# Token recurrence, eight-head attention and routed clipped feed-forward over four units

A Trainium2 kernel in raw Bass, and a series of changes to it. Each change is traced through the code, then its result is given.

The kernel runs four units through three stages, token recurrence (T), attention with routing (A) and expert feed-forward (F), and each step works on up to three units at once. Five engine programs walk the same `plan` list of pieces through `run`, and each executes only the pieces in its own dictionary. Matmul results go through four PSUM slots: the tensor engine waits on `free` and signals `full`, and the scalar or vector engine reads the slot and signals `free`. Named semaphores such as `h2n`, `te` and `stack` order the SBUF buffers, and `s_first`, `s_const`, `s_zero` and `s_hot` order the start-up loads and fills. The sync engine spills the q and k parts to DRAM, reloads them stacked into `qs` and `ks`, and stores the output.

## The inputs

The reference program's inputs, by name, type and shape:

~~~text
x: float32 [8, 256, 128]
L0_tok_Wf: float32 [128, 128]
L0_tok_bf: float32 [128]
L0_tok_Wi: float32 [128, 128]
L0_tok_bi: float32 [128]
L0_tok_Wh: float32 [128, 128]
L0_tok_bh: float32 [128]
L0_attn_q_w: float32 [128, 128]
L0_attn_kv_w: float32 [256, 128]
L0_ffn_gate_w: float32 [128, 16]
L0_ffn_gate_b: float32 [16]
L0_ffn_shared_w1: float32 [128, 192]
L0_ffn_shared_b1: float32 [192]
L0_ffn_shared_w2: float32 [96, 128]
L0_ffn_shared_b2: float32 [128]
L0_ffn_shared_act: float32 [5]
L0_ffn_expert_w1: float32 [16, 128, 192]
L0_ffn_expert_b1: float32 [16, 192]
L0_ffn_expert_w2: float32 [16, 96, 128]
L0_ffn_expert_b2: float32 [16, 128]
L0_ffn_expert_act: float32 [16, 5]
~~~

## The kernel

This version passes the check below. Parts that the changes do not touch are left out, as marked.

~~~python
from contextlib import ExitStack
import numpy as np
import concourse.bass as bass
from concourse import mybir
F32 = mybir.dt.float32
F32R = mybir.dt.float32r
ALU = mybir.AluOpType
ACT = mybir.ActivationFunctionType
AX_X = mybir.AxisListType.X
P = 128
B, T, D = 8, 256, 128
N = T + 1
W = N + 1
UNITS = B // 2
H, DH = 8, 16
PAIRS = H // 2
E, I = 16, 96
NE = E + 1
NF = -(-NE * I // P)
CH = 5
SCORE_SCALE = float(D) ** -0.5
EPS = 1e-5
SET_EXP_LN = 6
SET_EXP_TANH = 0
STEP = 3
LAST = slice(2 * W - 2 - STEP * (P - 1), 2 * W - 1, STEP)
ROWS = ((N - 1 - LAST.start) // STEP, P - 1)
CONSTS = {}
_at = 0
for _name, _n in (("wtok", 3 * P), ("btok", 3), ("cmat", P), ("omat", P), ("wq", P), ("wk", P), ("wv", P),
                  ("ident", P), ("ones32", 64), ("mask8", P), ("maskp", 2), ("hot", H), ("gate_w", E),
                  ("gate_b", E), ("rank", E), ("b2", P), ("par", 7 * NF)):
    CONSTS[_name] = (_at, _at + _n)
    _at += _n
NCONST = _at
NFIRST = CONSTS["wq"][0]
KR = 96
NSLOT = 4
NB = 3
NTE = 8
BURSTS = ((0, 4), (4, 8), (8, NF))
BURST_AT = {5: 0, 9: 1}
ROUTE = 5
def attention_pieces():
    st = lambda s: [("st", s, c, t) for c in range(2) for t in range(PAIRS)]
    mx = lambda s: [("max", s, c, t) for c in range(2) for t in range(PAIRS)]
    mixed = [p for pair in zip(mx(1), st(0)) for p in pair]
    return (mx(0) + [("mlast", 0)] + mx(1)[:2] + [("mtop", 0)] + mx(1)[2:3] + [("plast", 0)] + mx(1)[3:4] + st(0)[:4]
            + mixed[8:] + [("mlast", 1), ("pv", 0), ("mtop", 1), ("plast", 1), ("norm", 0)] + st(1)
            + [("pv", 1), ("norm", 1)])
def plan(f, a, t):
    LONG, EARLY = 9, 4
    attention = [("A", *p) for p in attention_pieces()] if a else []
    tokens = [("T", "token", k) for k in range(9)] if t else []
    both = lambda which: [x for x in (("A", which, 2), ("T", which, 1)) if (a if x[0] == "A" else t)]
    rest = {0: both("center"), 1: both("variance"), 2: both("scale") + [("T", "project")] * t + [("A", "gate")] * a}
    out = []
    if t and not f:
        out += tokens[:EARLY]
        tokens = [[x] for x in tokens[EARLY:]] + [[]] * EARLY
    else:
        tokens = [[x] for x in tokens]
    for beat in range(NF):
        if beat < LONG:
            here = attention[len(attention) * beat // LONG:len(attention) * (beat + 1) // LONG]
        else:
            here = rest.get(beat - LONG, [("A", "route", beat - LONG - 3)] * (a and beat - LONG >= 3))
        parts = 4 if beat < LONG else 1
        cut = [len(here) * n // parts for n in range(parts)] + [len(here)] * (5 - parts)
        quarter = [here[x:y] for x, y in zip(cut, cut[1:])]
        last = f and beat > 0
        out += [("F", "g", beat)] * f + quarter[0]
        out += [("F", "clip_up", beat - 1)] * last + quarter[1] + [("F", "u", beat)] * f
        out += [("F", "gated", beat - 1)] * last
        if f and beat - 1 in BURST_AT:
            out.append(("F", "add", BURST_AT[beat - 1]))
        out += quarter[2] + [("F", "cw", beat - 1)] * last + quarter[3] + [("F", "clip_gate", beat)] * f
        if beat < LONG and t:
            out += tokens[beat]
        if t and beat == LONG - 1:
            out.append(("T", "token", 9))
        if f and beat in BURST_AT:
            out.append(("F", "down", BURST_AT[beat]))
    route = [("A", "route", k) for k in range(NF - LONG - 3, ROUTE)] if a else []
    out += [("F", "clip_up", NF - 1), ("F", "gated", NF - 1)] * f + route[:1] + [("F", "cw", NF - 1)] * f
    out += [("A", "split")] * a + [("F", "down", len(BURSTS) - 1)] * f + route[1:]
    out += [("F", "add", len(BURSTS) - 1)] * f + [("A", "cwt"), ("A", "keep")] * a + [("F", "out")] * f
    return out
SLOTS_OF = {"g": ("g",), "u": ("u",), "cw": ("cw",), "max": ("max",), "mlast": ("mlast",), "plast": ("plast",),
            "st": ("st",), "pv": ("pv",), "center": ("cent",), "variance": ("var",), "scale": ("xc",), "project": ("q", "k", "v0", "v1"),
            "gate": ("gate",), "cwt": ("cwt",), "down": ("down",),
            "out": ("out",)}
def slot_uses(pieces):
    uses = []
    for _, piece, *numbers in pieces:
        names = ("zf", "zi", "zh") if (piece, numbers) == ("token", [0]) else SLOTS_OF.get(piece, ())
        uses += [(n, *numbers) if piece != "token" else (n,) for n in names]
    return uses
STEPS = {-2: (0, 0, 1), -1: (0, 1, 1), 0: (1, 1, 1), 2: (1, 1, 0), 3: (1, 0, 0)}
LOOPED = UNITS - 2
PLANS = {i: plan(*stages) for i, stages in STEPS.items()}
USES = {i: {name: n for n, name in enumerate(slot_uses(p))} for i, p in PLANS.items()}
assert len(USES[0]) % NSLOT == 0
BASE = {}
# ... lines 105 to 108 left out
class Step:
    def __init__(self, kind, i):
        self.kind, self.i = kind, i
        self.plan = PLANS[kind]
    def unit(self, stage):
        return self.i + {"F": 0, "A": 1, "T": 2}[stage]
    def use(self, name):
        n = BASE[self.kind] + USES[self.kind][name]
        before = n // NSLOT
        if self.kind == 0:
            before = self.i * (len(USES[0]) // NSLOT) + before
        return n % NSLOT, before
def build(nc, x_in, consts_in, sel_in, w1_in, w2_in, spill, out):
    ctx = ExitStack()
    with ctx:
        def sb(name, shape, dt=F32):
            return ctx.enter_context(nc.sbuf_tensor(name, shape, dt))
        def sem(name):
            return ctx.enter_context(nc.semaphore(name))
# ... lines 128 to 188 left out
        slot_mem = [ctx.enter_context(nc.psum_tensor(f"slot{i}", [P, 2, 512], F32)) for i in range(NSLOT)]
        def const(name):
            a, b = CONSTS[name]
            return cst[:, a:b]
# ... lines 193 to 195 left out
        UB, HA, GHI, GLO, UHI, ULO, WSC = range(7)
# ... lines 197 to 206 left out
        S = {n: sem("r_" + n) for n in names}
        block = ctx.enter_context(nc.Block())
        def ge(eng, name, value):
            if not isinstance(value, int) or value > 0:
                eng.wait_ge(S[name] if isinstance(name, str) else name, value)
        def slot(st, name):
            return slot_mem[st.use(name)[0]]
        def take(eng, st, name):
            i, before = st.use(name)
            ge(eng, free[i], before)
        def filled(eng, st, name):
            i, before = st.use(name)
            eng.wait_ge(full[i], before + 1)
        def released(eng, st, name):
            i, before = st.use(name)
            eng.wait_ge(free[i], before + 1)
        def fill(instr, st, name):
            instr.then_inc(full[st.use(name)[0]], 1)
        def release(instr, st, name):
            instr.then_inc(free[st.use(name)[0]], 1)
        def run(eng, pieces, unrolled=False):
            def step(kind, i):
                st = Step(kind, i)
                for stage, piece, *numbers in st.plan:
                    if piece in pieces:
                        pieces[piece](st, st.unit(stage), *numbers)
            step(-2, -2)
            step(-1, -1)
            if unrolled:
                for i in range(LOOPED):
                    step(0, i)
            else:
                with eng.Fori(0, LOOPED) as i:
                    step(0, i)
            step(LOOPED, LOOPED)
            step(LOOPED + 1, LOOPED + 1)
        x_units = x_in.rearrange("p (u s t) -> u p s t", u=UNITS, s=2)
        out_units = out.rearrange("(s u) n c -> u s n c", s=2)
        NSTACK = 9
        SMALL = 19
        SETUP = 10
        INIT = 4
        ZEROED = 7
        @block.sync
        def _(sp):
            sp.dma_start(xt[:, :, :], x_units[0]).then_inc(s_x, 16)
            sp.dma_start(cst[:, 0:NFIRST], consts_in[:, 0:NFIRST]).then_inc(s_first, 16)
            sp.dma_start(cst[:, NFIRST:], consts_in[:, NFIRST:]).then_inc(s_const, 16)
            sp.dma_start(w1_stage, w1_in).then_inc(s_w1, 16)
            sp.dma_start(sel_stage, sel_in).then_inc(s_sel, 16)
            sp.dma_start(w2[:, :, :], w2_in.rearrange("p (c n) -> p c n", n=P)).then_inc(s_w2, 16)
            def token(st, u, k):
                if k == 1 and u + 1 < UNITS:
                    released(sp, st, ("zh",))
                    sp.dma_start(xt[:, :, :], x_units[u + 1]).then_inc(s_x, 16)
            def project(st, u):
                for k, name in enumerate(("q", "k")):
                    ge(sp, name + "h", u + 1)
                    released(sp, st, (name,))
                    sp.dma_start(spill[u][2 * k:2 * k + 2].rearrange("k p s n -> p k s n"),
                                 (qhl, khl)[k][:, :, :, :].bitcast(F32)).then_inc(S["spill"], 16)
                if st.kind == -2:
                    sp.wait_ge(s_zero, 1)
                ge(sp, "h2n", 2 * u)
                sp.wait_ge(S["spill"], 32 * (u + 1))
                for r, src in enumerate((0, 1, 0)):
                    sp.dma_start(qs[32 * r:32 * r + 32, :, :, :].bitcast(F32),
                                 spill[u][src].rearrange("(t p) s n -> p s t n", p=32)).then_inc(S["stack"], 16)
                for r, src in enumerate((2, 2, 3)):
                    by_head = spill[u][src].rearrange("(t i p) s n -> i p s t n", i=2, p=16)
                    for i in range(2):
                        sp.dma_start(ks[32 * r + 16 * i:32 * r + 16 * i + 16, :, :, i, :].bitcast(F32), by_head[i])\
                          .then_inc(S["stack"], 16)
            def store(st, u):
                released(sp, st, ("out",))
                for s in range(2):
                    dst = out_units[u]
                    sp.dma_start(dst[s, 0:256, :].rearrange("(c p) n -> p c n", p=P), osb[:, 2 * s:2 * s + 2, :])\
                      .then_inc(s_out, 16)
                    sp.dma_start(dst[s, 256:257, :], osb[ROWS[s]:ROWS[s] + 1, 4, :]).then_inc(s_out, 16)
            run(sp, {"token": token, "project": project, "out": store}, unrolled=True)
            sp.wait_ge(s_out, 64 * UNITS + 1)
        @block.gpsimd
        def _(pool):
            pool.memset(one[:, :], 1.0).then_inc(s_init, 1)
            pool.memset(eps[:, :], EPS).then_inc(s_init, 1)
            pool.memset(rmax[:, :, 0:1], 0.0).then_inc(s_init, 1)
            pool.memset(h1[:, :, :], 0.5).then_inc(s_init, 1)
            pool.wait_ge(s_init, 4)
            pool.memset(credit[:, :], 1.0).then_inc(s_out, 1)
            pool.wait_ge(s_out, 1)
            pool.memset(vpad[:, :, :, :, :], 0.0).then_inc(s_clear, 1)
            g = nc.gpsimd
            def token(st, u, k):
                if k == 2:
                    ge(pool, "zmin", u + 1)
                    g.tensor_tensor(dlog, zmin[:, 1, :, :], zmin[:, 0, :, :], ALU.subtract).then_inc(S["dlog"], 1)
                    ge(pool, "ef", u + 1)
                    ge(pool, "dlog", u + 1)
                    g.tensor_tensor(wlog, dlog, zmin[:, 2, :, :], ALU.add).then_inc(S["wlog"], 1)
                    g.tensor_scalar(half[:, :, :], zabs[:, 0, :, :], 1.0, 0.5, ALU.add, ALU.mult).then_inc(S["half"], 1)
                elif k == 4:
                    ge(pool, "rmax", 2 * u + 2)
                    ge(pool, "es", u)
                    g.tensor_tensor(earg[:, 0, :, :], rmax[:, :, 0:T], rmax[:, :, 1:N], ALU.subtract).then_inc(S["dec"], 1)
                    g.tensor_tensor(earg[:, 1, :, :], wlog, rmax[:, :, 1:N], ALU.subtract).then_inc(S["trm"], 1)
                    ge(pool, "drel", u + 1)
                    g.tensor_tensor(earg[:, 2, :, :], dlog, drel[:, :, :], ALU.subtract).then_inc(S["rar"], 1)
                    g.tensor_tensor(fexp[:, :, :], rmax[:, :, 1:N], drel[:, :, :], ALU.subtract).then_inc(S["fin"], 1)
                elif k == 6:
                    ge(pool, "rfac", u + 1)
                    ge(pool, "gfac", u + 1)
                    g.tensor_tensor(gate[:, :, :], gate[:, :, :], half[:, :, :], ALU.mult).then_inc(S["rg"], 1)
                    ge(pool, "er", u + 1)
                    g.tensor_tensor(earg[:, 2, :, :], earg[:, 2, :, :], half[:, :, :], ALU.mult).then_inc(S["rr"], 1)
                    ge(pool, "rr", u + 1)
                    ge(pool, "eq", u + 1)
                    g.tensor_tensor(earg[:, 2, :, :], earg[:, 2, :, :], drel[:, :, :], ALU.add).then_inc(S["den"], 1)
            def cw_(st, u, c):
                ge(pool, "gg", NF * u + c + 1)
                released(pool, st, ("cw", c))
                if c >= NTE:
                    burst = next(b for b, (_, end) in enumerate(BURSTS) if end > c - NTE)
                    filled(pool, st, ("down", burst))
                g.tensor_tensor(te[:, c % NTE, :, :], tbuf[:, c % NB, :, :], ubuf[:, c % NB, :, :], ALU.mult)\
                    .then_inc(S["te"], 1)
            pool.wait_ge(s_clear, 1)
            run(pool, {"token": token, "cw": cw_})
        @block.scalar
        def _(act):
            a = nc.scalar.activation
            def tables(number):
                nc.scalar.add_instruction(mybir.InstLoadActFuncSet(
                    name=nc.get_next_instruction_name(), act_func_set_id=number, ins=[], outs=[]))
            def token(st, u, k):
                flat = lambda ap: ap.rearrange("p s t -> p (s t)")
                btok = const("btok")
                if k == 0:
                    ge(act, "h1", u)
                    for j, name in enumerate(("zf", "zi", "zh")):
                        filled(act, st, (name,))
                        release(a(flat(zs[:, j, :, :]), slot(st, (name,))[:, 0, :], ACT.Identity, bias=btok[:, j:j + 1]),
                                st, (name,))
                elif k == 1:
                    released(act, st, ("zi",))
                    a(zabs[:, :, :, :], zs[:, 0:2, :, :], ACT.Abs).then_inc(S["zabs"], 1)
                elif k == 2:
                    ge(act, "zabs", u + 1)
                    a(zabs[:, 0, :, :], zabs[:, 0, :, :], ACT.Exp, scale=-1.0).then_inc(S["ef"], 1)
                    a(zabs[:, 1, :, :], zabs[:, 1, :, :], ACT.Tanh, scale=0.5).then_inc(S["ti"], 1)
                    ge(act, "zmin", u + 1)
                    a(gate[:, :, :], zmin[:, 2, :, :], ACT.Tanh, scale=0.5).then_inc(S["tm"], 1)
                elif k == 3:
                    ge(act, "dlog", u + 1)
                    a(drel[:, :, :], dlog, ACT.Relu).then_inc(S["drel"], 1)
                elif k == 5:
# ... lines 363 to 367 left out
                    ge(act, "fin", u + 1)
                    a(drel[:, :, :], drel[:, :, :], ACT.Exp, scale=-1.0).then_inc(S["eq"], 1)
                    a(fexp[:, :, :], fexp[:, :, :], ACT.Exp).then_inc(S["efin"], 1)
            def center(st, u, which):
                stat = (stat1, stat2)[which - 1]
                filled(act, st, ("cent", which))
                release(a(stat[:, :, :], slot(st, ("cent", which))[:, :, 0:W], ACT.Square), st, ("cent", which))
            def variance(st, u, which):
# ... lines 376 to 380 left out
                released(act, st, ("var", which))
                a(stat[:, :, :], stat[:, :, :], ACT.Exp, scale=-0.5).then_inc(S[f"rs{which}"], 1)
                if st.kind == -2:
                    clamps()
                if which == 1 or st.kind == LOOPED:
                    tables(SET_EXP_TANH)
            def project(st, u):
                filled(act, st, ("q",))
                a(qh[:, :, :], slot(st, ("q",))[:, :, 0:W], ACT.Copy).then_inc(S["qh"], 1)
                filled(act, st, ("k",))
                a(kh[:, :, :], slot(st, ("k",))[:, :, 0:W], ACT.Copy).then_inc(S["kh"], 1)
                if st.kind == -2:
                    act.wait_ge(s_clear, 1)
                ge(act, "h2n", 2 * u)
                for s in range(2):
                    dst = vpad[:, s, :, :, :].rearrange("p c (j i) x -> p (c j) (i x)", i=2)
                    filled(act, st, (f"v{s}",))
                    src = slot(st, (f"v{s}",))[:, 0, 0:256].rearrange("p (cj i x) -> p cj i x", i=2, x=DH)
                    for i in range(2):
                        a(dst[:, :, 48 * i:48 * i + DH], src[:, :, i, :], ACT.Copy).then_inc(S["vpad"], 1)
                if st.kind == -2:
                    act.wait_ge(s_w1, 16)
                    a(w1h[:, :, :, :].rearrange("p k c n -> p (k c n)"), w1_stage, ACT.Copy).then_inc(s_seta, 1)
                    act.wait_ge(s_sel, 16)
                    a(sel[:, :, :].rearrange("p c n -> p (c n)"), sel_stage, ACT.Copy).then_inc(s_seta, 1)
            def mlast(st, u, s):
                name = ("mlast", s)
                filled(act, st, name)
                a(qs[KR:KR + H, s, :, 0:256], slot(st, name)[KR:KR + H, 1:2, 0:256].to_broadcast([H, PAIRS, 256]),
                  ACT.Copy, scale=-1.0).then_inc(S["nm"], 1)
            def plast(st, u, s):
                name = ("plast", s)
                filled(act, st, name)
                release(a(pl[:, s, :], slot(st, name)[:, 0, 0:W], ACT.Exp, scale=SCORE_SCALE), st, name)
            def st_(st, u, s, c, t):
# ... lines 416 to 424 left out
                release(a(pt[:, c, 2 * t:2 * t + 2, :], slot(st, name)[:, :, 0:W], ACT.Exp, scale=SCORE_SCALE), st, name)
            def split(st, u):
                released(act, st, ("xc", 2))
                if st.kind != -1:
                    filled(act, st, ("u", NF - 1))
                a(xh[:, :, :], xn2[:, :, :], ACT.Copy).then_inc(S["xh"], 1)
            def route(st, u, k):
                if k == ROUTE - 2:
                    ge(act, "gtop", u + 1)
                    a(gm[:, 5, :], gm[:, 4, :], ACT.Exp).then_inc(S["gexp"], 1)
            def cwt_(st, u):
                filled(act, st, ("cwt",))
                a(cwt[:, :, 0:256], slot(st, ("cwt",))[:, 0, :].rearrange("p (s t) -> p s t", s=2), ACT.Copy)
                release(a(cwt[:, :, 256], slot(st, ("cwt",))[:, 1, ROWS[0]:ROWS[1] + 1:ROWS[1] - ROWS[0]], ACT.Copy),
                        st, ("cwt",))
            def keep(st, u):
                if st.kind != -1:
                    released(act, st, ("down", len(BURSTS) - 1))
                a(h2[:, :, :], h2n[:, :, :], ACT.Copy).then_inc(S["h2"], 1)
            def gate_half(st, u, c):
                filled(act, st, ("g", c))
                if c >= NB:
                    ge(act, "gg", NF * u + c + 1 - NB)
                release(a(gbuf[:, c % NB, :, :], slot(st, ("g", c))[:, :, 0:W], ACT.Identity, bias=par[:, B1G, c:c + 1]),
                        st, ("g", c))
                if c:
                    tanh(u, c - 1)
            def up_half(st, u, c):
                filled(act, st, ("u", c))
                if c >= NB:
                    ge(act, "te", NF * u + c + 1 - NB)
                release(a(ubuf[:, c % NB, :, :], slot(st, ("u", c))[:, :, 0:W], ACT.Identity, bias=fpar[:, UB, c:c + 1]),
                        st, ("u", c))
                if c == NF - 1:
                    tanh(u, c)
            def tanh(u, c):
                ge(act, "gclip", NF * u + c + 1)
                if c >= NB:
                    ge(act, "te", NF * u + c + 1 - NB)
                a(tbuf[:, c % NB, :, :], gbuf[:, c % NB, :, :], ACT.Tanh, scale=fpar[:, HA, c:c + 1])\
                    .then_inc(S["th"], 1)
            def out_(st, u):
                filled(act, st, ("out",))
                ge(act, s_out, 64 * u + 1)
                for k in range(CH):
                    last = a(osb[:, k, :].rearrange("p (d h) -> p h d", h=H),
                             slot(st, ("out",))[:, k // 4, (k % 4) * P:(k % 4 + 1) * P].rearrange("p (h d) -> p h d", h=H),
                             ACT.Copy)
                release(last, st, ("out",))
            def clamps():
                raw = par[:, CLG:CLU + 1, :].rearrange("p k c -> p (k c)")
                act.wait_ge(s_const, 16)
                a(clt[:, 0, :], raw, ACT.Abs).then_inc(s_seta, 1)
                act.wait_ge(s_seta, 1)
                a(clt[:, 1, :], clt[:, 0, :], ACT.Exp, scale=-1.0).then_inc(s_seta, 1)
                act.wait_ge(s_seta, 2)
                a(clt[:, 2, :], clt[:, 1, :], ACT.Ln, bias=one[:, :]).then_inc(s_seta, 1)
            tables(SET_EXP_TANH)
            act.wait_ge(s_init, INIT)
            act.wait_ge(s_first, 16)
            run(act, {"token": token, "center": center, "variance": variance, "project": project, "mlast": mlast,
                      "plast": plast, "st": st_, "split": split, "route": route, "cwt": cwt_, "keep": keep,
                      "g": gate_half, "u": up_half, "out": out_})
        @block.vector
        def _(dve):
            v = nc.vector
            def token(st, u, k):
                if k == 1:
                    released(dve, st, ("zh",))
                    ge(dve, "wlog", u)
                    v.tensor_scalar(zmin[:, :, :, :], zs[:, :, :, :], 0.0, None, ALU.min).then_inc(S["zmin"], 1)
                    v.tensor_scalar(zpos[:, :, :], zs[:, 2, :, :], 0.0, 0.5, ALU.max, ALU.add).then_inc(S["zpos"], 1)
                elif k == 3:
                    ge(dve, "wlog", u + 1)
# ... lines 499 to 525 left out
                elif k == 9:
# ... lines 527 to 529 left out
                    v.tensor_tensor(h1[:, :, 1:N], earg[:, 2, :, :], state[:, :, :], ALU.mult).then_inc(S["h1"], 1)
            def scale(st, u, which):
                name = ("xc", which)
                ge(dve, f"rs{which}", u + 1)
                filled(dve, st, name)
                xn, stat = ((xn1, stat1), (xn2, stat2))[which - 1]
                release(v.tensor_tensor(xn[:, :, :], slot(st, name)[:, :, 0:W], stat[:, :, :], ALU.mult), st, name)
            def project(st, u):
                if st.kind == -2:
                    dve.wait_ge(s_const, 16)
                for name, hi, lo in (("q", qh, ql), ("k", kh, kl)):
                    filled(dve, st, (name,))
                    ge(dve, name + "h", u + 1)
                    release(v.tensor_tensor(lo[:, :, :], slot(st, (name,))[:, :, 0:W], hi[:, :, :].bitcast(F32),
                                            ALU.subtract), st, (name,))
                for s in range(2):
                    name = (f"v{s}",)
                    filled(dve, st, name)
                    ge(dve, "vpad", 4 * u + 2 * s + 2)
                    release(v.tensor_tensor(vlast[:, s, :], slot(st, name)[:, 0, 256:384], const("mask8"), ALU.mult),
                            st, name)
                if st.kind == -2:
                    v.tensor_copy(ks[KR:KR + H, :, :, :, :].rearrange("p s t i n -> p s (t i) n"),
                                  const("hot")[KR:KR + H, :].unsqueeze(1).unsqueeze(3).to_broadcast([H, 2, H, W]))\
                     .then_inc(s_hot, 1)
                    parameters()
            def last_position(u):
                ge(dve, "stack", 16 * NSTACK * (u + 1))
                for s in range(2):
                    dq = bq[:, s, :].rearrange("p (t x) -> p t x", x=130)[:, :, KR:KR + 2]
                    v.tensor_tensor(dq, qs[0:KR, s, :, 256:257].bitcast(F32).to_broadcast([KR, PAIRS, 2]),
                                    const("maskp")[0:KR, :].unsqueeze(1).to_broadcast([KR, PAIRS, 2]), ALU.mult)\
                        .then_inc(S["bq"], 1)
                    dk = bk[:, s, :].rearrange("p (t x) -> p t x", x=130)[:, :, 0:2]
                    v.tensor_copy(dk, ks[:, s, :, :, 256].bitcast(F32)).then_inc(S["bk"], 1)
            def max_(st, u, s, c, t):
                if (s, c, t) == (0, 0, 0):
                    last_position(u)
                name = ("max", s, c, t)
                filled(dve, st, name)
                release(v.tensor_reduce(mx[:, s, c, 2 * t:2 * t + 2], slot(st, name)[:, :, 0:N], AX_X, ALU.max), st, name)
            def mtop(st, u, s):
                name = ("mlast", s)
                filled(dve, st, name)
                ge(dve, "nm", 2 * u + s + 1)
                release(v.tensor_reduce(mxl[KR:KR + H, s:s + 1], slot(st, name)[KR:KR + H, 0, 0:N], AX_X, ALU.max), st, name)
                released(dve, st, name)
                v.tensor_scalar(qs[KR:KR + H, s, :, 256], mxl[KR:KR + H, s:s + 1].to_broadcast([H, PAIRS]), -1.0, None,
                                ALU.mult).then_inc(S["nml"], 1)
            def norm(st, u, s):
                name = ("pv", s)
                filled(dve, st, name)
                ge(dve, "h2n", 2 * u + s)
                v.reciprocal(rden[:, :], slot(st, name)[:, 1, 0:W]).then_inc(S["rden"], 1)
                ge(dve, "rden", 2 * u + s + 1)
                release(v.tensor_tensor(rden[:, :], slot(st, name)[:, 0, 0:W], rden[:, :], ALU.mult), st, name)
                released(dve, st, name)
                v.tensor_tensor(h2n[:, s, 0:N], rden[:, 0:N], h1[:, s, 0:N], ALU.add).then_inc(S["h2n"], 1)
            def wide(ap):
                return ap.unsqueeze(2).to_broadcast([P, CH, E])
            def gate_(st, u):
                filled(dve, st, ("gate",))
                release(v.tensor_tensor(gl[:, 0, :, :],
                                        slot(st, ("gate",))[:, 0, 0:CH * E].rearrange("p (k e) -> p k e", e=E),
                                        const("gate_b").unsqueeze(1).to_broadcast([P, CH, E]), ALU.add), st, ("gate",))
            def route(st, u, k):
                after = lambda n: ge(dve, "cwl", u * SMALL + n)
                done = lambda ins: ins.then_inc(S["cwl"], 1)
# ... lines 598 to 622 left out
                elif k == 4:
# ... lines 624 to 637 left out
                    done(v.tensor_tensor(cwp[:, :, 32:32 + NE], cw[:, :, :], cwp[:, :, 0:NE], ALU.subtract))
            def split(st, u):
                ge(dve, "xh", u + 1)
                v.tensor_tensor(xl[:, :, :], xn2[:, :, :], xh[:, :, :].bitcast(F32), ALU.subtract).then_inc(S["xl"], 1)
            def clip_gate(st, u, c):
                released(dve, st, ("g", c))
                p = c % NB
                v.tensor_scalar(gbuf[:, p, :, :], gbuf[:, p, :, :], fpar[:, GHI, c:c + 1], fpar[:, GLO, c:c + 1],
                                ALU.min, ALU.max).then_inc(S["gclip"], 1)
            def clip_up(st, u, c):
                released(dve, st, ("u", c))
                p = c % NB
                v.tensor_scalar(ubuf[:, p, :, :], ubuf[:, p, :, :], fpar[:, UHI, c:c + 1], fpar[:, ULO, c:c + 1],
                                ALU.min, ALU.max).then_inc(S["uclip"], 1)
            def gated(st, u, c):
                p = c % NB
                ge(dve, "th", NF * u + c + 1)
                v.scalar_tensor_tensor(tbuf[:, p, :, :], tbuf[:, p, :, :], 1.0, gbuf[:, p, :, :], ALU.add, ALU.mult)\
                    .then_inc(S["gg"], 1)
            def cw_(st, u, c):
                p = c % NB
                filled(dve, st, ("cw", c))
                ge(dve, "uclip", NF * u + c + 1)
                release(v.tensor_tensor(ubuf[:, p, :, :], slot(st, ("cw", c))[:, :, 0:W], ubuf[:, p, :, :], ALU.mult),
                        st, ("cw", c))
            def add(st, u, b):
                name = ("down", b)
                filled(dve, st, name)
                if b == 0:
                    ge(dve, "h2", u + 1)
                else:
                    released(dve, st, ("down", b - 1))
                last = b == len(BURSTS) - 1
                release(v.tensor_tensor((yo if last else h2)[:, :, :], slot(st, name)[:, :, 0:W], h2[:, :, :], ALU.add),
                        st, name)
            steps = [0]
            def then(ins):
                steps[0] += 1
                ins.then_inc(s_setd, 1)
                dve.wait_ge(s_setd, steps[0])
            def parameters():
                raw = par[:, CLG:CLU + 1, :].rearrange("p k c -> p (k c)")
                dve.wait_ge(s_seta, 3)
                then(v.scalar_tensor_tensor(clt[:, 0, :], raw, 0.0, clt[:, 2, :], ALU.max, ALU.add))
                cg, cu = clt[:, 0, 0:NF], clt[:, 0, NF:2 * NF]
                then(v.tensor_copy(fpar[:, GHI, :], cg))
                then(v.tensor_scalar(fpar[:, GLO, :], cg, -1.0, None, ALU.mult))
                then(v.tensor_tensor(fpar[:, UHI, :], par[:, SHIFT, :], cu, ALU.add))
                then(v.tensor_tensor(fpar[:, ULO, :], par[:, SHIFT, :], cu, ALU.subtract))
                then(v.tensor_tensor(fpar[:, UB, :], par[:, B1U, :], par[:, SHIFT, :], ALU.add))
                then(v.tensor_scalar(fpar[:, HA, :], par[:, ALPHA, :], 0.5, None, ALU.mult))
                then(v.tensor_scalar(fpar[:, WSC, :], par[:, GSCALE, :], 0.5, None, ALU.mult))
                dve.wait_ge(s_w2, 16)
                then(v.tensor_tensor(w2[:, :, :], w2[:, :, :], fpar[:, WSC, :].unsqueeze(2).to_broadcast([P, NF, P]),
                                     ALU.mult))
                dve.wait_ge(s_seta, 4)
                then(v.tensor_tensor(w1l[:, :, :, :].rearrange("p k c n -> p (k c n)"), w1_stage,
                                     w1h[:, :, :, :].rearrange("p k c n -> p (k c n)").bitcast(F32), ALU.subtract))
            for tile in (ks[0:KR, :, :, :, :], qs[KR:KR + H, :, :, N:W], bq[:, :, :], bk[:, :, :], cwt[:, :, N:W]):
                v.memset(tile.bitcast(F32), 0.0).then_inc(s_zero, 1)
            v.memset(h2n[:, :, N:W], 0.5).then_inc(s_zero, 1)
            v.memset(cwp[:, :, :], 0.0).then_inc(s_zero, 1)
            v.memset(cw[:, :, E:NE], 1.0)
            dve.wait_ge(s_first, 16)
            dve.wait_ge(s_init, INIT)
            run(dve, {"token": token, "scale": scale, "project": project, "max": max_, "mtop": mtop, "norm": norm,
                      "gate": gate_, "route": route, "split": split, "clip_gate": clip_gate, "clip_up": clip_up,
                      "gated": gated, "cw": cw_, "add": add})
        @block.tensor
        def _(pe):
            def mm(out_, lhsT, rhs, start=True, stop=True, **k):
                return nc.tensor.matmul(out_, lhsT, rhs, start=start, stop=stop, **k)
            def token(st, u, k):
                if k:
                    return
                pe.wait_ge(s_x, 16 * (u + 1))
                wtok = const("wtok").rearrange("p (k n) -> p k n", n=P)
                xall = xt[:, :, :].rearrange("p s t -> p (s t)")
                for j, name in enumerate(("zf", "zi", "zh")):
                    take(pe, st, (name,))
                    fill(mm(slot(st, (name,))[:, 0, :], wtok[:, j, :], xall), st, (name,))
            def centered(st, u, name, which):
                take(pe, st, name)
                ge(pe, ("h1", "h2n")[which - 1], (u + 1, 2 * u + 2)[which - 1])
                for s in range(2):
                    last = mm(slot(st, name)[:, s, 0:W], const("cmat"), (h1, h2n)[which - 1][:, s, :])
                fill(last, st, name)
            def center(st, u, which):
                centered(st, u, ("cent", which), which)
            def scale(st, u, which):
                centered(st, u, ("xc", which), which)
            def variance(st, u, which):
                name = ("var", which)
                take(pe, st, name)
                released(pe, st, ("cent", which))
                for s in range(2):
                    last = mm(slot(st, name)[:, s, 0:W], const("omat"), (stat1, stat2)[which - 1][:, s, :])
                fill(last, st, name)
            def project(st, u):
                if st.kind == -2:
                    pe.wait_ge(s_const, 16)
                released(pe, st, ("xc", 1))
                for name in ("q", "k"):
                    take(pe, st, (name,))
                    for s in range(2):
                        last = mm(slot(st, (name,))[:, s, 0:W], const("w" + name), xn1[:, s, :])
                    fill(last, st, (name,))
                for s in range(2):
                    name = (f"v{s}",)
                    take(pe, st, name)
                    for c in range(2):
                        mm(slot(st, name)[:, 0, c * P:(c + 1) * P], xn1[:, s, c * P:(c + 1) * P], const("wv"))
                    fill(mm(slot(st, name)[:, 0, 256:384], xn1[:, s, 256:257].to_broadcast([P, P]), const("wv")), st, name)
            def max_(st, u, s, c, t):
                name = ("max", s, c, t)
                if (s, c, t) == (0, 0, 0):
                    ge(pe, "stack", 16 * NSTACK * (u + 1))
                    if st.kind == -1:
                        pe.wait_ge(s_zero, ZEROED)
                        pe.wait_ge(s_hot, 1)
                take(pe, st, name)
                for i in range(2):
                    last = mm(slot(st, name)[:, i, 0:W], qs[0:KR, s, t, c * P:(c + 1) * P], ks[0:KR, 1 - s, t, i, :])
                fill(last, st, name)
            def mlast(st, u, s):
                name = ("mlast", s)
                take(pe, st, name)
                ge(pe, "bq", 2 * u + 2)
                for k in range(H):
                    t, i = divmod(k, 2)
                    mm(slot(st, name)[:, 0, 0:W], bq[:, s, t * P:(t + 1) * P], ks[0:KR, 1 - s, t, i, :],
                       start=(k == 0), stop=(k == H - 1))
                released(pe, st, ("max", s, 1, PAIRS - 1))
                for c in range(2):
                    last = mm(slot(st, name)[KR:KR + H, 1, c * P:(c + 1) * P], mx[:, s, c, :], ident)
                fill(last, st, name)
            def plast(st, u, s):
                name = ("plast", s)
                take(pe, st, name)
# ... lines 777 to 783 left out
            def st_(st, u, s, c, t):
                name = ("st", s, c, t)
                take(pe, st, name)
                for i in range(2):
                    last = mm(slot(st, name)[:, i, 0:W], ks[:, 1 - s, t, i, c * P:(c + 1) * P], qs[:, s, t, :])
                fill(last, st, name)
            def pv(st, u, s):
                name = ("pv", s)
                take(pe, st, name)
# ... lines 793 to 817 left out
            def cwt_(st, u):
                name = ("cwt",)
                take(pe, st, name)
                ge(pe, "cwl", SMALL * (u + 1))
                for k in range(CH):
                    last = nc.tensor.transpose(slot(st, name)[:, k // 4, (k % 4) * P:(k % 4 + 1) * P], cwp[:, k, :], ident)
                fill(last, st, name)
# ... lines 825 to 837 left out
            def gate_half(st, u, c):
                half_(st, u, c, 0)
            def up_half(st, u, c):
                half_(st, u, c, 1)
            def cw_(st, u, c):
                name = ("cw", c)
                take(pe, st, name)
                if c == 0:
                    pe.wait_ge(s_seta, 5)
                    ge(pe, "h2", u + 1)
                for s in range(2):
                    last = mm(slot(st, name)[:, s, 0:W], sel[:, c, :], cwt[:, s, :])
                fill(last, st, name)
            def down(st, u, b):
                name = ("down", b)
                take(pe, st, name)
                begin, end = BURSTS[b]
                if b == 0:
                    for s in range(2):
                        mm(slot(st, name)[:, s, 0:W], const("b2"), cwt[:, s, :].bitcast(F32), stop=False)
                for c in range(begin, end):
                    ge(pe, "te", NF * u + c + 1)
                    for s in range(2):
                        last = mm(slot(st, name)[:, s, 0:W], w2[:, c, :], te[:, c % NTE, s, :],
                                  start=(c == begin and b > 0), stop=(c == end - 1))
                fill(last, st, name)
            def out_(st, u):
                name = ("out",)
                take(pe, st, name)
                released(pe, st, ("down", len(BURSTS) - 1))
                for k in range(CH):
                    s, c = divmod(k, 2)
                    src = yo[:, s, c * P:(c + 1) * P] if k < 4 else yo[:, :, :].rearrange("p s t -> p (s t)")[:, LAST]
                    last = nc.tensor.transpose(slot(st, name)[:, k // 4, (k % 4) * P:(k % 4 + 1) * P], src, ident)
                fill(last, st, name)
            pe.wait_ge(s_first, 16)
            pe.wait_ge(s_init, INIT)
            run(pe, {"token": token, "center": center, "variance": variance, "scale": scale, "project": project, "max": max_,
                     "mlast": mlast, "plast": plast, "st": st_, "pv": pv, "gate": gate_, "cwt": cwt_, "g": gate_half,
                     "u": up_half, "cw": cw_, "down": down, "out": out_})
def layout(inputs):
    f = lambda n: np.asarray(inputs[n])
    j = np.arange(P)
    perm = (j % DH) * H + j // DH
    x = f("x")[[0, 4, 1, 5, 2, 6, 3, 7]].transpose(2, 0, 1).reshape(P, B * T)
    feats = NF * P
    expert_of = np.minimum(np.arange(feats) // I, NE)
    def per_feature(shared, expert):
        v = np.concatenate([np.asarray(expert).reshape(E), np.asarray(shared).reshape(1), np.zeros(1, np.float32)])
        return v[expert_of].reshape(NF, P).T
    def features(a):
        v = np.concatenate([a.reshape(-1), np.zeros(feats - NE * I, np.float32)])
        return v.reshape(NF, P).T
# ... lines 891 to 928 left out
def kernel(**inputs):
# ... lines 930 to 933 left out
    args = [nc.dram_tensor(k, a.shape, mybir.dt.from_np(a.dtype), kind="ExternalInput").ap() for k, a in arrays.items()]
    out = nc.dram_tensor("out", (B, N, D), F32, kind="ExternalOutput").ap()
    spill = nc.dram_tensor("spill", (UNITS, 4, P, 2, W), F32, kind="Internal").ap()
# ... lines 937 to 940 left out
~~~

## The check

Each version is built for the chip and then run in the instruction-level simulator with its race detector on. The run must end, and the outputs must be finite and agree with the reference within bounds. A version can fail by a data race (a PSUM bank conflict among them), a semaphore race, a deadlock, NaN or inf, wrong values, a read of memory that it has not written, or a refusal by the build. The simulator fills memory that was never written with NaN and refuses most reads of bytes that still belong to an earlier tile.

## Change 1, to the kernel above

~~~diff
--- before.py
+++ after.py
@@ -45,21 +45,18 @@
     st = lambda s: [("st", s, c, t) for c in range(2) for t in range(PAIRS)]
     mx = lambda s: [("max", s, c, t) for c in range(2) for t in range(PAIRS)]
     mixed = [p for pair in zip(mx(1), st(0)) for p in pair]
-    return (mx(0) + [("mlast", 0)] + mx(1)[:2] + [("mtop", 0)] + mx(1)[2:3] + [("plast", 0)] + mx(1)[3:4] + st(0)[:4]
-            + mixed[8:] + [("mlast", 1), ("pv", 0), ("mtop", 1), ("plast", 1), ("norm", 0)] + st(1)
-            + [("pv", 1), ("norm", 1)])
+    return (mx(0) + [("mlast", 0)] + mx(1)[:1] + [("plast", 0)] + mx(1)[1:2] + st(0)[:2] + mixed[4:] + [("mlast", 1)]
+            + [("pv", 0), ("norm", 0), ("plast", 1)] + st(1) + [("pv", 1), ("norm", 1)])
 def plan(f, a, t):
-    LONG, EARLY = 9, 4
+    LONG = 9
     attention = [("A", *p) for p in attention_pieces()] if a else []
     tokens = [("T", "token", k) for k in range(9)] if t else []
     both = lambda which: [x for x in (("A", which, 2), ("T", which, 1)) if (a if x[0] == "A" else t)]
     rest = {0: both("center"), 1: both("variance"), 2: both("scale") + [("T", "project")] * t + [("A", "gate")] * a}
     out = []
     if t and not f:
-        out += tokens[:EARLY]
-        tokens = [[x] for x in tokens[EARLY:]] + [[]] * EARLY
-    else:
-        tokens = [[x] for x in tokens]
+        out += tokens
+        tokens = []
     for beat in range(NF):
         if beat < LONG:
             here = attention[len(attention) * beat // LONG:len(attention) * (beat + 1) // LONG]
@@ -68,23 +65,20 @@
         parts = 4 if beat < LONG else 1
         cut = [len(here) * n // parts for n in range(parts)] + [len(here)] * (5 - parts)
         quarter = [here[x:y] for x, y in zip(cut, cut[1:])]
-        last = f and beat > 0
         out += [("F", "g", beat)] * f + quarter[0]
-        out += [("F", "clip_up", beat - 1)] * last + quarter[1] + [("F", "u", beat)] * f
-        out += [("F", "gated", beat - 1)] * last
-        if f and beat - 1 in BURST_AT:
-            out.append(("F", "add", BURST_AT[beat - 1]))
-        out += quarter[2] + [("F", "cw", beat - 1)] * last + quarter[3] + [("F", "clip_gate", beat)] * f
-        if beat < LONG and t:
-            out += tokens[beat]
+        out += [("F", "clip_up", beat - 1)] * (f and beat > 0) + quarter[1] + [("F", "u", beat)] * f
+        out += [("F", "gated", beat - 1)] * (f and beat > 0) + quarter[2]
+        out += [("F", "cw", beat - 1)] * (f and beat > 0) + quarter[3] + [("F", "clip_gate", beat)] * f
+        if beat < LONG:
+            out += tokens[beat:beat + 1]
         if t and beat == LONG - 1:
             out.append(("T", "token", 9))
         if f and beat in BURST_AT:
             out.append(("F", "down", BURST_AT[beat]))
     route = [("A", "route", k) for k in range(NF - LONG - 3, ROUTE)] if a else []
     out += [("F", "clip_up", NF - 1), ("F", "gated", NF - 1)] * f + route[:1] + [("F", "cw", NF - 1)] * f
-    out += [("A", "split")] * a + [("F", "down", len(BURSTS) - 1)] * f + route[1:]
-    out += [("F", "add", len(BURSTS) - 1)] * f + [("A", "cwt"), ("A", "keep")] * a + [("F", "out")] * f
+    out += [("A", "split")] * a + route[1:] + [("F", "down", len(BURSTS) - 1)] * f
+    out += [("A", "cwt"), ("A", "keep")] * a + [("F", "out")] * f
     return out
 SLOTS_OF = {"g": ("g",), "u": ("u",), "cw": ("cw",), "max": ("max",), "mlast": ("mlast",), "plast": ("plast",),
             "st": ("st",), "pv": ("pv",), "center": ("cent",), "variance": ("var",), "scale": ("xc",), "project": ("q", "k", "v0", "v1"),
@@ -568,7 +562,7 @@
                 name = ("max", s, c, t)
                 filled(dve, st, name)
                 release(v.tensor_reduce(mx[:, s, c, 2 * t:2 * t + 2], slot(st, name)[:, :, 0:N], AX_X, ALU.max), st, name)
-            def mtop(st, u, s):
+            def mlast(st, u, s):
                 name = ("mlast", s)
                 filled(dve, st, name)
                 ge(dve, "nm", 2 * u + s + 1)
@@ -579,7 +573,6 @@
             def norm(st, u, s):
                 name = ("pv", s)
                 filled(dve, st, name)
-                ge(dve, "h2n", 2 * u + s)
                 v.reciprocal(rden[:, :], slot(st, name)[:, 1, 0:W]).then_inc(S["rden"], 1)
                 ge(dve, "rden", 2 * u + s + 1)
                 release(v.tensor_tensor(rden[:, :], slot(st, name)[:, 0, 0:W], rden[:, :], ALU.mult), st, name)
@@ -660,7 +653,7 @@
                 ge(dve, "uclip", NF * u + c + 1)
                 release(v.tensor_tensor(ubuf[:, p, :, :], slot(st, ("cw", c))[:, :, 0:W], ubuf[:, p, :, :], ALU.mult),
                         st, ("cw", c))
-            def add(st, u, b):
+            def down(st, u, b):
                 name = ("down", b)
                 filled(dve, st, name)
                 if b == 0:
@@ -700,9 +693,9 @@
             v.memset(cw[:, :, E:NE], 1.0)
             dve.wait_ge(s_first, 16)
             dve.wait_ge(s_init, INIT)
-            run(dve, {"token": token, "scale": scale, "project": project, "max": max_, "mtop": mtop, "norm": norm,
+            run(dve, {"token": token, "scale": scale, "project": project, "max": max_, "mlast": mlast, "norm": norm,
                       "gate": gate_, "route": route, "split": split, "clip_gate": clip_gate, "clip_up": clip_up,
-                      "gated": gated, "cw": cw_, "add": add})
+                      "gated": gated, "cw": cw_, "down": down})
         @block.tensor
         def _(pe):
             def mm(out_, lhsT, rhs, start=True, stop=True, **k):
~~~

The change reorders the attention, token and burst pieces, folds the vector engine's `mtop` and `add` into `mlast` and `down`, and drops the `h2n` wait in `norm`. Two things are to be checked: whether each engine's `full` and `free` waits can be met in the new `plan` order, and whether the `reciprocal` into `rden` is ordered after the preceding `h2n` add's read of `rden`.

All engines walk one `plan`, so a wait can be met when its signalling piece stands earlier in the list, or in the same piece without a circle inside it. `mtop` and `add` are no keys of `SLOTS_OF`, so the slot uses keep their number. `mlast` needs the last `max` release, which stands earlier. `down` 0, 1 and 2 need `te` of chunks up to 3, 7 and 12; `cw` of chunk c stands in beat c + 1, that of chunk 12 after the last beat, each ahead of the burst that needs it. These waits can be met.

In `norm` the slot release rides on the multiply. The add after it reads `rden[:, 0:N]` and signals only `h2n`. In step -1, `plan(0, 1, 1)`, only `plast`, `st` and `pv` pieces stand between `("norm", 0)` and `("norm", 1)`, and the vector dictionary has none of them. The next vector instruction is therefore the `reciprocal` over all 258 columns of `rden`.

Its `filled` waits for the matmuls of `("pv", 1)`, and nothing in `norm` waits for the add. The Trainium skill's VectorE page denies that DRAIN is a data fence but measures only stale reads; this overwrite after a read breaks the detector's ordering rule.

Verdict: it fails with a data race.

Result: the version failed with a data race.

~~~text
RaceCondition: Single-core race (core 0)
WRITE(rden) without proper synchronization with prior op READ(rden) which is DVE instruction #76, but this WRITE is only synchronized with DVE instructions through #75.
Prior Instruction I-1350 : DVE TensorTensor wait:S[psum_free0]>=11 out=[dt.float32@h2n_set:[[516, 128], [1, 257]]] in=[dt.float32@rden_set:[[258, 128], [1, 257]], dt.float32@h1_set:[[516, 128], [1, 257]]] op=AluOpType.add  update:S[r_h2n]++1
Current Instruction I-1352 : DVE Reciprocal wait:S[psum_full2]>=13 out=[dt.float32@rden_set:[[258, 128], [1, 258]]] in=[dt.float32@slot2_set+512:[[1024, 128], [1, 258]]]  update:S[r_rden]++1
~~~

## Change 2, to the kernel above

~~~diff
--- before.py
+++ after.py
@@ -45,21 +45,18 @@
     st = lambda s: [("st", s, c, t) for c in range(2) for t in range(PAIRS)]
     mx = lambda s: [("max", s, c, t) for c in range(2) for t in range(PAIRS)]
     mixed = [p for pair in zip(mx(1), st(0)) for p in pair]
-    return (mx(0) + [("mlast", 0)] + mx(1)[:2] + [("mtop", 0)] + mx(1)[2:3] + [("plast", 0)] + mx(1)[3:4] + st(0)[:4]
-            + mixed[8:] + [("mlast", 1), ("pv", 0), ("mtop", 1), ("plast", 1), ("norm", 0)] + st(1)
-            + [("pv", 1), ("norm", 1)])
+    return (mx(0) + [("mlast", 0)] + mx(1)[:1] + [("plast", 0)] + mx(1)[1:2] + st(0)[:2] + mixed[4:] + [("mlast", 1)]
+            + [("pv", 0), ("norm", 0), ("plast", 1)] + st(1) + [("pv", 1), ("norm", 1)])
 def plan(f, a, t):
-    LONG, EARLY = 9, 4
+    LONG = 9
     attention = [("A", *p) for p in attention_pieces()] if a else []
     tokens = [("T", "token", k) for k in range(9)] if t else []
     both = lambda which: [x for x in (("A", which, 2), ("T", which, 1)) if (a if x[0] == "A" else t)]
     rest = {0: both("center"), 1: both("variance"), 2: both("scale") + [("T", "project")] * t + [("A", "gate")] * a}
     out = []
     if t and not f:
-        out += tokens[:EARLY]
-        tokens = [[x] for x in tokens[EARLY:]] + [[]] * EARLY
-    else:
-        tokens = [[x] for x in tokens]
+        out += tokens
+        tokens = []
     for beat in range(NF):
         if beat < LONG:
             here = attention[len(attention) * beat // LONG:len(attention) * (beat + 1) // LONG]
@@ -68,23 +65,20 @@
         parts = 4 if beat < LONG else 1
         cut = [len(here) * n // parts for n in range(parts)] + [len(here)] * (5 - parts)
         quarter = [here[x:y] for x, y in zip(cut, cut[1:])]
-        last = f and beat > 0
         out += [("F", "g", beat)] * f + quarter[0]
-        out += [("F", "clip_up", beat - 1)] * last + quarter[1] + [("F", "u", beat)] * f
-        out += [("F", "gated", beat - 1)] * last
-        if f and beat - 1 in BURST_AT:
-            out.append(("F", "add", BURST_AT[beat - 1]))
-        out += quarter[2] + [("F", "cw", beat - 1)] * last + quarter[3] + [("F", "clip_gate", beat)] * f
-        if beat < LONG and t:
-            out += tokens[beat]
+        out += [("F", "clip_up", beat - 1)] * (f and beat > 0) + quarter[1] + [("F", "u", beat)] * f
+        out += [("F", "gated", beat - 1)] * (f and beat > 0) + quarter[2]
+        out += [("F", "cw", beat - 1)] * (f and beat > 0) + quarter[3] + [("F", "clip_gate", beat)] * f
+        if beat < LONG:
+            out += tokens[beat:beat + 1]
         if t and beat == LONG - 1:
             out.append(("T", "token", 9))
         if f and beat in BURST_AT:
             out.append(("F", "down", BURST_AT[beat]))
     route = [("A", "route", k) for k in range(NF - LONG - 3, ROUTE)] if a else []
     out += [("F", "clip_up", NF - 1), ("F", "gated", NF - 1)] * f + route[:1] + [("F", "cw", NF - 1)] * f
-    out += [("A", "split")] * a + [("F", "down", len(BURSTS) - 1)] * f + route[1:]
-    out += [("F", "add", len(BURSTS) - 1)] * f + [("A", "cwt"), ("A", "keep")] * a + [("F", "out")] * f
+    out += [("A", "split")] * a + route[1:] + [("F", "down", len(BURSTS) - 1)] * f
+    out += [("A", "cwt"), ("A", "keep")] * a + [("F", "out")] * f
     return out
 SLOTS_OF = {"g": ("g",), "u": ("u",), "cw": ("cw",), "max": ("max",), "mlast": ("mlast",), "plast": ("plast",),
             "st": ("st",), "pv": ("pv",), "center": ("cent",), "variance": ("var",), "scale": ("xc",), "project": ("q", "k", "v0", "v1"),
@@ -568,7 +562,7 @@
                 name = ("max", s, c, t)
                 filled(dve, st, name)
                 release(v.tensor_reduce(mx[:, s, c, 2 * t:2 * t + 2], slot(st, name)[:, :, 0:N], AX_X, ALU.max), st, name)
-            def mtop(st, u, s):
+            def mlast(st, u, s):
                 name = ("mlast", s)
                 filled(dve, st, name)
                 ge(dve, "nm", 2 * u + s + 1)
@@ -660,7 +654,7 @@
                 ge(dve, "uclip", NF * u + c + 1)
                 release(v.tensor_tensor(ubuf[:, p, :, :], slot(st, ("cw", c))[:, :, 0:W], ubuf[:, p, :, :], ALU.mult),
                         st, ("cw", c))
-            def add(st, u, b):
+            def down(st, u, b):
                 name = ("down", b)
                 filled(dve, st, name)
                 if b == 0:
@@ -700,9 +694,9 @@
             v.memset(cw[:, :, E:NE], 1.0)
             dve.wait_ge(s_first, 16)
             dve.wait_ge(s_init, INIT)
-            run(dve, {"token": token, "scale": scale, "project": project, "max": max_, "mtop": mtop, "norm": norm,
+            run(dve, {"token": token, "scale": scale, "project": project, "max": max_, "mlast": mlast, "norm": norm,
                       "gate": gate_, "route": route, "split": split, "clip_gate": clip_gate, "clip_up": clip_up,
-                      "gated": gated, "cw": cw_, "add": add})
+                      "gated": gated, "cw": cw_, "down": down})
         @block.tensor
         def _(pe):
             def mm(out_, lhsT, rhs, start=True, stop=True, **k):
@@ -734,8 +728,6 @@
                     last = mm(slot(st, name)[:, s, 0:W], const("omat"), (stat1, stat2)[which - 1][:, s, :])
                 fill(last, st, name)
             def project(st, u):
-                if st.kind == -2:
-                    pe.wait_ge(s_const, 16)
                 released(pe, st, ("xc", 1))
                 for name in ("q", "k"):
                     take(pe, st, (name,))
@@ -752,9 +744,6 @@
                 name = ("max", s, c, t)
                 if (s, c, t) == (0, 0, 0):
                     ge(pe, "stack", 16 * NSTACK * (u + 1))
-                    if st.kind == -1:
-                        pe.wait_ge(s_zero, ZEROED)
-                        pe.wait_ge(s_hot, 1)
                 take(pe, st, name)
                 for i in range(2):
                     last = mm(slot(st, name)[:, i, 0:W], qs[0:KR, s, t, c * P:(c + 1) * P], ks[0:KR, 1 - s, t, i, :])
@@ -870,7 +859,7 @@
                     src = yo[:, s, c * P:(c + 1) * P] if k < 4 else yo[:, :, :].rearrange("p s t -> p (s t)")[:, LAST]
                     last = nc.tensor.transpose(slot(st, name)[:, k // 4, (k % 4) * P:(k % 4 + 1) * P], src, ident)
                 fill(last, st, name)
-            pe.wait_ge(s_first, 16)
+            pe.wait_ge(s_const, 16)
             pe.wait_ge(s_init, INIT)
             run(pe, {"token": token, "center": center, "variance": variance, "scale": scale, "project": project, "max": max_,
                      "mlast": mlast, "plast": plast, "st": st_, "pv": pv, "gate": gate_, "cwt": cwt_, "g": gate_half,
~~~

The change reorders the pieces, folds `mtop` into `mlast` and `add` into `down`, moves the tensor engine's `s_const` wait to its start, and drops its `s_zero` and `s_hot` waits. Two things are to be checked: whether the remaining waits order the memsets and the `hot` copy into `ks` before the matmuls reading them, and whether `mlast` and `down` wait only on work reachable in the new order.

The vector engine issues eight memsets before `run`, seven of them signalling `s_zero`. Its release of `("xc", 1)` comes later on that queue, strict FIFO by the Trainium skill's PSUM page, and the tensor engine's `project` waits for it ahead of any `max_`. `max_` reads `ks[0:KR]`, ordered by `stack` at 144, nine DMAs of 16. The `hot` rows are read by `st_`; before it, `mlast` waits `ge(pe, "bq", 2 * u + 2)`, and both `bq` writes follow the copy and the self-waits in `parameters`. `s_const` also covers the first constant load: both DMAs span 128 partitions, hence 16 engines, and the DMA page lands each increment after that engine's earlier writes.

`mlast` on the tensor engine needs `bq`, signalled in the first `max` piece, and the release of the last `max` piece for its s. Scalar's `nm` and the vector reduction follow within the piece. `down` 0, 1 and 2 need `te` through chunks 3, 7 and 12, and stand at the end of beat 5, at the end of beat 9 and after `("cw", 12)`; `cw` of each chunk c below 12 stands in beat c + 1. The `h2` wait is met by `keep` one step earlier.

Verdict: it passes the check.

Result: the version passed the check.

## Change 3, on top of change 2

~~~diff
--- before.py
+++ after.py
@@ -27,8 +27,8 @@
 ROWS = ((N - 1 - LAST.start) // STEP, P - 1)
 CONSTS = {}
 _at = 0
-for _name, _n in (("wtok", 3 * P), ("btok", 3), ("cmat", P), ("omat", P), ("wq", P), ("wk", P), ("wv", P),
-                  ("ident", P), ("ones32", 64), ("mask8", P), ("maskp", 2), ("hot", H), ("gate_w", E),
+for _name, _n in (("wtok", 3 * P), ("btok", 3), ("cmat", P), ("omat", P), ("hot", H), ("wq", P), ("wk", P), ("wv", P),
+                  ("ident", P), ("ones32", 64), ("mask8", P), ("maskp", 2), ("gate_w", E),
                   ("gate_b", E), ("rank", E), ("b2", P), ("par", 7 * NF)):
     CONSTS[_name] = (_at, _at + _n)
     _at += _n
@@ -728,6 +728,8 @@
                     last = mm(slot(st, name)[:, s, 0:W], const("omat"), (stat1, stat2)[which - 1][:, s, :])
                 fill(last, st, name)
             def project(st, u):
+                if st.kind == -2:
+                    pe.wait_ge(s_const, 16)
                 released(pe, st, ("xc", 1))
                 for name in ("q", "k"):
                     take(pe, st, (name,))
@@ -744,6 +746,9 @@
                 name = ("max", s, c, t)
                 if (s, c, t) == (0, 0, 0):
                     ge(pe, "stack", 16 * NSTACK * (u + 1))
+                    if st.kind == -1:
+                        pe.wait_ge(s_zero, ZEROED)
+                        pe.wait_ge(s_hot, 1)
                 take(pe, st, name)
                 for i in range(2):
                     last = mm(slot(st, name)[:, i, 0:W], qs[0:KR, s, t, c * P:(c + 1) * P], ks[0:KR, 1 - s, t, i, :])
@@ -859,7 +864,7 @@
                     src = yo[:, s, c * P:(c + 1) * P] if k < 4 else yo[:, :, :].rearrange("p s t -> p (s t)")[:, LAST]
                     last = nc.tensor.transpose(slot(st, name)[:, k // 4, (k % 4) * P:(k % 4 + 1) * P], src, ident)
                 fill(last, st, name)
-            pe.wait_ge(s_const, 16)
+            pe.wait_ge(s_first, 16)
             pe.wait_ge(s_init, INIT)
             run(pe, {"token": token, "center": center, "variance": variance, "scale": scale, "project": project, "max": max_,
                      "mlast": mlast, "plast": plast, "st": st_, "pv": pv, "gate": gate_, "cwt": cwt_, "g": gate_half,
~~~

The change places `hot` before `wq` in `CONSTS`, starts the tensor engine on `s_first`, and restores its `s_const` wait in `project` and its `s_zero` and `s_hot` waits in `max_`. Two things are to be checked: whether every constant the tensor engine reads before `s_const` lies below `NFIRST`, and whether `s_zero` reaches `ZEROED` and `s_hot` reaches 1 without depending on the waiting `max_`.

`CONSTS` now puts `wtok` at columns 0 to 384, `btok` to 387, `cmat` to 515, `omat` to 643 and `hot` to 651; `NFIRST`, the start of `wq`, is 651. In step -2, `plan(0, 0, 1)` gives the tensor engine `token`, `center`, `variance`, `scale` and then `project`. The first four read `wtok`, `cmat` and `omat`, all below 651 and so within the load that raises `s_first` to 16. `wq` is read only behind `pe.wait_ge(s_const, 16)`. The Trainium skill's DMA page makes the full 16 the sign that all data has landed.

`s_zero` gets five increments from the memset loop, one from `h2n` and one from `cwp`: 7, equal to `ZEROED`, issued before any vector wait. `s_hot` gets its 1 from the copy in the vector engine's `project` of step -2. Ahead of it stand waits for `s_const`, the fills of `q`, `k`, `v0` and `v1`, `qh`, `kh`, and `vpad` at 2 and 4. The second constant load supplies `s_const`, the tensor and scalar `project` of that same step supply the rest, and scalar also needs `s_clear` from gpsimd. The waiting `max_` belongs to step -1, so no circle forms.

Verdict: it passes the check.

Result: the version passed the check.
